# A change to a kernel

A Trainium2 kernel in raw Bass for eight cores. Each change is traced through the code before it is run; then its result is given, and at the end why.

## The inputs

From the reference program:

~~~python
kernel_name = 'mk_adaln_d1_jaxref_r8_9c6698'
~~~

The reference program's inputs, by name, type and shape, before any split over the cores:

~~~text
L0_attn_x: float32 [8, 1024, 128]
L0_attn_W_qk: float32 [128, 1024]
L0_attn_b_qk: float32 [1024]
L0_attn_W_v: float32 [128, 512]
L0_attn_b_v: float32 [512]
L0_attn_W_out: float32 [512, 128]
L0_attn_b_out: float32 [128]
L0_attn_ln_gamma: float32 [128]
L0_attn_ln_beta: float32 [128]
L0_ffn_W_lin: float32 [128, 128]
L0_ffn_b_lin: float32 [128]
L0_ffn_gate_w: float32 [8, 128]
L0_ffn_left: float32 [8, 128, 4]
L0_ffn_right: float32 [8, 4, 128]
L0_c: float32 [8, 128]
L0_wmod: float32 [128, 768]
~~~

## The kernel

This version passes the check below. Parts that the changes do not touch are left out, as marked.

~~~python
from contextlib import ExitStack
import concourse.bass as bass
from concourse import mybir
ALU = mybir.AluOpType
ACT = mybir.ActivationFunctionType
AX = mybir.AxisListType.X
F32 = mybir.dt.float32
F32R = mybir.dt.float32r
U32 = mybir.dt.uint32
I32 = mybir.dt.int32
P = 128
BANK = 512
N_CORES = 8
LN_EPS = 1e-5
RSQRT2 = 2 ** -0.5
GATE_FLOOR = 0.25
RSQRT_BITS = float(0x5F3759DF)
RSQRT_UNIT = 0.7235409043083311
RSQRT_FACTORS = [(-0.6537130386005559, 0.8935266390693527), (-3.069275774888926, 2.7565011067560543)]
STAGES = 8
def wait(eng, sem, value):
    if value > 0:
        eng.wait_ge(sem, value)
class Steps:
    def __init__(self, eng, sem):
        self.eng, self.sem, self.n = eng, sem, 0
    def did(self, instruction):
        self.n += 1
        return instruction.then_inc(self.sem, 1)
    def settle(self, n=None):
        self.eng.wait_ge(self.sem, self.n if n is None else n)
def build_adaln(nc, x, w_qk, b_qk, w_v, b_v, w_out, vectors, w_fused, right, c_col, wmod, out):
    S, D = x.shape
    H, DH = 8, w_v.shape[1] // 8
    E, R, _ = right.shape
    PAIRS = H // 2
    HALVES = S // BANK
    JT = S // P
    IT = BANK // P
    ER = E * R
    MODS = wmod.shape[1] // D
    SCALE = DH ** -0.5
    FW = D + E + ER
    SA, CA, GA, SB, CB, GB = range(MODS)
    UNITS = [(0, 0), (0, 1)] + [(p, 0) for p in range(1, PAIRS)] + [(p, 1) for p in range(1, PAIRS)]
    NU = len(UNITS)
    LAST = NU - 1
    STEPS = NU * JT
    GROUPS = STEPS // 2
    FINISHED = [max(n for n, (_, half) in enumerate(UNITS) if half == q) for q in range(HALVES)]
    FIRST = [min(n for n, (_, half) in enumerate(UNITS) if half == q) for q in range(HALVES)]
    LEAD = JT + 3
    RING = 8
    POOL_LAST = JT - 3
    ROW_ORDER = list(range(0, JT, 2)) + list(range(1, JT, 2))
    LATER = [(1, 0), (1, 1), (1, 2), (2, 0), (2, 1), (2, 2), (3, 0), (3, 1), (3, 2), (1, 3), (2, 3), (3, 3)]
    EARLY = 2
    BETWEEN = {3: 4, 5: 5, 7: 6, 9: 7, 13: 9, 17: 10, 21: 11}
    BEHIND = {0: 2, 1: 3, 11: 8}
    assert D == P and 2 * DH == P and JT == 2 * IT and ER * IT == P and HALVES == 2
    with ExitStack() as ctx:
        def sb(name, shape, dt=F32):
            return ctx.enter_context(nc.sbuf_tensor(name, shape, dt))
        def sem(name):
            return ctx.enter_context(nc.semaphore(name))
        psum = ctx.enter_context(nc.psum_tensor("psum", [P, 8, BANK], F32))
        ps_rows, ps_rows2 = psum[:, 0:2, :], psum[:, 4:6, :]
        ps_o, ps_misc = psum[:, 6, :], psum[:, 7, :]
        x_banks = [psum[:, 2, :], psum[:, 3, :]], [psum[:, 0, :], psum[:, 1, :]]
        late_mods = psum[:, 2, :]
        first_max = psum[:, 6, :]
        f_banks = [[psum[:, 0, :], psum[:, 1, :]], [psum[:, 3, :], psum[:, 4, :]]]
        small = psum[:, 0, 0:8 * IT]
        y_late = [psum[:, 3, :], psum[:, 4, :]]
        late_den = ps_misc[:, 0:2 * IT]
        tw_bank = psum[:, 5, 0:P]
        warm_bank = psum[:, 5, :]
        def scores(j):
            return psum[:, 2 + j % 2 * 2:4 + j % 2 * 2, :]
        def v_bank(j):
            return psum[:, (2 if j < IT else 6) + j % 2, :]
        def qk_bank(p, k):
            return psum[:, 4 + k, :] if p == 0 else psum[:, 6 + k, :] if (p, k) in LATER[:EARLY] else ps_misc
        def rows_banks(r):
            return ps_rows2 if r < LEAD and r % 2 == 1 else ps_rows
        def row_at(r):
            n, i = divmod(r, JT)
            return n, ROW_ORDER[i]
        def h2_bank(q, i):
            return ps_misc[:, i * 2 * P:(i + 1) * 2 * P] if q == 0 else f_banks[1][i][:, 0:2 * P]
        def y_tile(q, k):
            return psum[:, 1 + q, k * P:(k + 1) * P]
        def tiles_at(q):
            return slice(q * IT, (q + 1) * IT)
# ... lines 95 to 97 left out
        W = H * P + H * DH
# ... lines 99 to 107 left out
        prob_sum = [sb(f"prob_sum{i}", [P, 2 * BANK]) for i in range(2)]
# ... lines 109 to 120 left out
        ones = sb("ones", [P, DH])
# ... lines 122 to 128 left out
        N_COLS = 5
# ... lines 130 to 132 left out
        right_bd, rightb = sb("right_bd", [P, IT, D]), sb("rightb", [P, IT, D])
        iota_u = sb("iota_u", [P, IT, E], U32)
        res = sb("res", [P, JT, D])
        shift_bias = sb("shift_bias", [P, E + ER])
        late_rden = sb("late_rden", [P, 2 * IT])
        def lora_bank(q, i):
            return ps_o[:, i * 2 * P:(i + 1) * 2 * P] if q == 0 else psum[:, 2 - i, 0:2 * P]
        def as_tiles(bank):
            return bank.rearrange("p (t d) -> p t d", d=D)
        class Norm:
            def __init__(self, name, tiles):
                self.st = sb(f"{name}_st", [P, tiles, 6])
                self.mv = sb(f"{name}_mv", [P, tiles, 2])
                self.ve, self.rt, self.rs = (sb(f"{name}_{n}", [P, tiles]) for n in ("ve", "rt", "rs"))
                self.tiles, self.last = tiles, 0
# ... lines 148 to 152 left out
                def take(n, *shape, dt=F32):
                    return sb(f"{n}_{q}", [P, *shape], dt)[:]
# ... lines 155 to 166 left out
        ff = [FeedForward(q) for q in range(HALVES)]
        def over_tiles(ap, n=IT):
            return ap.unsqueeze(1).broadcast_to([P, n, ap.shape[-1]])
        def tokens_at(q):
            return slice(q * BANK, (q + 1) * BANK)
# ... lines 172 to 178 left out
        silu_exp, silu_made, mod_mm, mod_made, cols_made, bc_turned, bc_made, res_made = (sem(n) for n in (
            "silu_exp", "silu_made", "mod_mm", "mod_made", "cols_made", "bc_turned", "bc_made", "res_made"))
# ... lines 181 to 189 left out
        cols_mm, exp_done, weighed, summed, late_summed = (sem(n) for n in (
            "cols_mm", "exp_done", "weighed", "summed", "late_summed"))
        den_mm, den_copied, rden_made, o_copied, o_made, out_mm, y_added, dve_own = (sem(n) for n in (
            "den_mm", "den_copied", "rden_made", "o_copied", "o_made", "out_mm", "y_added", "dve_own"))
        y_rest_made, shift_mm, y_turned, x2_made, x2b_made, xn2_made, h2_turned, h2_made, fused_mm, fused_read = (sem(n) for n in (
            "y_rest_made", "shift_mm", "y_turned", "x2_made", "x2b_made", "xn2_made", "h2_turned", "h2_made", "fused_mm", "fused_read"))
        logits_made, router_exp_made, tw_made, tw_turned, twT_made, lora_mm, center_mm, root_made, part_made, early_made, out_made, stored = (sem(n) for n in (
            "logits_made", "router_exp_made", "tw_made", "tw_turned", "twT_made", "lora_mm", "center_mm", "root_made", "part_made", "early_made", "out_made", "stored"))
        x_tiles = x.rearrange("(p t) d -> p t d", p=P)
        out_tiles = out.rearrange("(p t) d -> p t d", p=P)
        W_PARTS = [slice(0, 2 * P), slice(H * P, W), slice(2 * P, H * P)]
        def head_rows(head):
            return slice(head * DH, (head + 1) * DH)
        def bias(p, k):
            return (bias_k, bias_q)[k % 2][:, p:p + 1]
        def high(p, k):
            return (k_hi, q_hi)[k % 2][:, p, tokens_at(k // 2)]
        def low(p, k):
            return (k_lo, q_lo)[k % 2][:, p, tokens_at(k // 2)]
        def weights(w, p, k):
            at = (2 * p + k % 2) * P
            return w[:, at:at + P]
        def stage_pairs(engine, at, landed):
            to, of = (w[:, at].rearrange("p (g n) -> p g n", n=2 * P) for w in (w_stage, w_qk))
            for here, there, n in ((0, DH, P), (P, 0, DH), (P + DH, 3 * DH, DH)):
                engine.dma_start(to[:, :, here:here + n], of[:, :, there:there + n]).then_inc(landed, 16)
        def qk_at(p, k):
            return k + 1 if p == 0 else 5 + LATER.index((p, k))
        def later(p, k):
            return LATER.index((p, k)) + 1
        def m_at(n):
            return 0 if n < 1 else (n + 1) // 2 * 32
        def sums_before(j):
            n, t = divmod(j, JT)
            return (late_summed, t - POOL_LAST) if n == LAST and t > POOL_LAST else (summed, n * (JT - 1) + max(t, 1))
        block = ctx.enter_context(nc.Block())
        @block.sync
        def _(sp):
            sp.dma_start(x_sb[:, tiles_at(0), :], x_tiles[:, tiles_at(0), :]).then_inc(x_landed[0], 16)
            sp.dma_start(x_sb[:, tiles_at(1), :], x_tiles[:, tiles_at(1), :]).then_inc(x_landed[1], 16)
            sp.dma_start(wmod_sb[:], wmod).then_inc(wmod_landed, 16)
            sp.dma_start(w_stage[:, W_PARTS[1]], w_v).then_inc(wv_landed, 16)
            sp.dma_start(wo_sb[:], w_out.rearrange("(g p) n -> p g n", p=P)).then_inc(wo_landed, 16)
            sp.dma_start(bv_sb[:], b_v).then_inc(wo_landed, 16)
            sp.dma_start(vecs[:], vectors).then_inc(vecs_landed, 16)
            stage_pairs(sp, W_PARTS[2], wrest_landed)
            sp.dma_start(wf[:], w_fused).then_inc(wf_landed, 16)
            sp.wait_ge(right_zeroed, 1)
            for k in range(IT):
                sp.dma_start(right_bd[k * ER:(k + 1) * ER, k, :], right.rearrange("e r o -> (e r) o")).then_inc(right_landed, 16)
            def maxima(n):
                wait(sp, mT_made, n)
                wait(sp, cols_mm, (n - 1) * JT)
                wait(sp, rows_zeroed, 2)
                for head in range(2):
                    sp.dma_start(m_rows[n % 2][head * DH:head * DH + 1, :].rearrange("o (t n) -> o t n", n=P).bitcast(F32),
                                 mT[n % 2][head * IT:(head + 1) * IT, :].bitcast(F32)).then_inc(m_landed[n % 2], 16)
            def store(q):
                for i in range(2):
                    wait(sp, *((early_made, 1) if q == 0 else (out_made, 2 + i * 2)))
                    at = slice(q * IT + i * 2, q * IT + i * 2 + 2)
                    sp.dma_start(out_tiles[:, at, :], ff[q].x2b[:, i * 2:i * 2 + 2, :]).then_inc(stored, 16)
            for n in range(1, NU):
                maxima(n)
            for q in range(HALVES):
                store(q)
            sp.wait_ge(stored, 16 * 2 * HALVES)
        @block.gpsimd
        def _(pool):
            G = nc.gpsimd
            own = Steps(pool, pool_own)
            own.did(G.memset(ident[:], 0.0))
# ... lines 262 to 266 left out
            for head in range(2):
                G.memset(minus[head * DH:head * DH + 1, :].bitcast(F32), -1.0).then_inc(minus_made, 1)
            wait(pool, minus_made, 2)
            for m in m_rows:
                G.memset(m[:].bitcast(F32), 0.0).then_inc(rows_zeroed, 1)
            G.memset(right_bd[:], 0.0).then_inc(right_zeroed, 1)
            def weights_low(i):
                at = W_PARTS[i]
                wait(pool, w_hi_made, i + 1)
                G.tensor_tensor(w_lo[:, at], w_stage[:, at], w_hi[:, at].bitcast(F32), ALU.subtract).then_inc(w_lo_made, 1)
            def first_low(i):
                p, k = (0, i) if i < 4 else LATER[i - 4]
                wait(pool, full_made, i + 1)
                if i < 4:
                    wait(pool, first_hi_made[k], 1)
                G.tensor_tensor(low(p, k), firsts[i], high(p, k).bitcast(F32), ALU.subtract).then_inc(first_lo_made, 1)
            for i in range(2):
                weights_low(i)
            wait(pool, h_made, 2)
            wait(pool, h_hi_made, 2)
            G.tensor_tensor(h_lo[:, tokens_at(1)], h_raw[:, tokens_at(1)], h_hi[:, tokens_at(1)].bitcast(F32), ALU.subtract).then_inc(h_lo_made[1], 1)
            for i in range(2):
# ... lines 289 to 293 left out
            def normalize(n):
                wait(pool, o_copied, n + 1)
                wait(pool, rden_made, (n + 1) * IT)
                wait(pool, out_mm, n)
                G.tensor_tensor(oT[:], o_sb[:], rden[:], ALU.mult).then_inc(o_made, 1)
            def residual(i):
                q, part = divmod(i, 3)
                at = tiles_at(q)
                if part == 0:
                    wait(pool, bc_made, 2)
                    wait(pool, xn1st_made if q == 0 else xn2nd_made, IT)
                    own.did(G.tensor_tensor(res[:, at, :], xn[:, at, :], over_tiles(bc[:, 1, :]), ALU.mult))
                elif part == 1:
                    own.settle()
                    own.did(G.tensor_tensor(res[:, at, :], res[:, at, :], x_sb[:, at, :], ALU.add))
                else:
                    own.settle()
                    G.tensor_tensor(res[:, at, :], res[:, at, :], over_tiles(bc[:, 2, :]), ALU.add).then_inc(res_made, 1)
            def add_bias(q):
                wait(pool, x2_made, (q + 1) * IT)
                wait(pool, bc_used, 2)
                wait(pool, root_made, 1)
                G.tensor_tensor(ff[q].x2b, ff[q].x2, over_tiles(bc[:, 4, :]), ALU.add).then_inc(x2b_made, 1)
            def sum_step(n, t):
                total = prob_sum[n % 2][:]
                if t == 1:
                    wait(pool, den_mm, n - 1)
                wait(pool, exp_done, n * JT + t + 1)
                if t > 1:
                    wait(pool, summed, n * (JT - 1) + t - 1)
                so_far = probs[n * JT % RING][:] if t == 1 else total
                G.tensor_tensor(total, so_far, probs[(n * JT + t) % RING][:], ALU.add).then_inc(summed, 1)
            for n in range(NU):
                if n >= 2:
                    normalize(n - 2)
                for t in range(1, JT if n < LAST else POOL_LAST + 1):
                    sum_step(n, t)
                    if 4 <= n <= 6 and t == 4:
                        residual(n - 4)
            for i in range(3, 6):
                residual(i)
            add_bias(1)
            pool.wait_ge(part_made, IT)
            pool.wait_ge(tw_made, 2)
            G.tensor_tensor(ff[0].x2b, ff[0].x2b, ff[0].yn, ALU.add).then_inc(early_made, 1)
        @block.scalar
        def _(act):
            A = nc.scalar
            act.dma_start(cT[:], c_col).then_inc(c_landed, 16)
            stage_pairs(act, W_PARTS[0], wqk_landed)
            for to, of, first in ((bias_k, 1, 0), (bias_k, 0, 1), (bias_q, 0, 0), (bias_q, 1, 1)):
                act.dma_start(to[head_rows(first), :], b_qk[head_rows(of), first::2], allow_slow_non_contiguous=True).then_inc(bias_landed, 16)
            act.wait_ge(c_landed, 16)
            A.activation(sig[:], cT[:], ACT.Exp, scale=-1.0).then_inc(silu_exp, 1)
            def split_w(i):
                A.copy(w_hi[:, W_PARTS[i]], w_stage[:, W_PARTS[i]]).then_inc(w_hi_made, 1)
            def h_high(q):
                wait(act, x_turned, q + 1)
                wait(act, mod_made, 1)
                A.activation(h_hi[:, tokens_at(q)], x_banks[0][q], ACT.Identity, scale=modT[:, CA:CA + 1], bias=modT[:, SA:SA + 1]).then_inc(h_hi_made, 1)
            def first_high(k):
                wait(act, qk_mm, qk_at(0, k))
                A.activation(high(0, k), qk_bank(0, k), ACT.Identity, bias=bias(0, k)).then_inc(first_hi_made[k], 1)
            def full(i):
                p, k = (0, i) if i < 4 else LATER[i - 4]
                wait(act, qk_mm, qk_at(p, k))
                if i == 1:
                    wait(act, first_hi_made[1], 1)
                A.activation(firsts[i], qk_bank(p, k), ACT.Identity, bias=bias(p, k)).then_inc(full_made, 1)
            def make_high(i):
                p, k = LATER[i]
                wait(act, qk_mm, qk_at(p, k))
                A.activation(high(p, k), qk_bank(p, k), ACT.Identity, bias=bias(p, k)).then_inc(hi_made, 1)
            def v_copy(j):
                wait(act, v_mm, j + 1)
                A.copy(v[:, j, :], v_bank(j)).then_inc(v_made, 1)
            def factors_copy(i):
                wait(act, bc_turned, i + 1)
                some = slice(0, IT) if i == 0 else slice(IT, N_COLS)
                A.copy(bc[:, some, :], as_tiles(ps_misc[:, 0:(some.stop - some.start) * D])).then_inc(bc_made, 1)
            def o_copy(n):
                wait(act, weighed, (n + 1) * JT)
                wait(act, o_made, n)
                A.copy(o_sb[:], ps_o).then_inc(o_copied, 1)
            def den_copy(n):
                wait(act, den_mm, n + 1)
                wait(act, rden_made, n * IT)
                A.copy(den_sb[:], ps_misc).then_inc(den_copied, 1)
            def h2_copy(q, i):
                wait(act, h2_turned, 2 if q == 0 else i + 3)
                A.copy(ff[q].h2T[:, i * 2 * P:(i + 1) * 2 * P], h2_bank(q, i)).then_inc(h2_made, 1)
            def router_exp(q):
                wait(act, logits_made, q + 1)
                A.activation(ff[q].ex, ff[q].lg, ACT.Exp).then_inc(router_exp_made, 1)
            def weighted_copy(q):
                wait(act, tw_turned, q + 1)
                A.copy(ff[q].twT, tw_bank).then_inc(twT_made, 1)
            def exp_step(j):
                if j >= RING:
                    wait(act, weighed, j - RING + 1)
                    wait(act, *sums_before(j - RING))
                elif j >= 4:
                    wait(act, first_lo_made, min(2 * (j - 3), 4 + EARLY))
                wait(act, cols_mm, j + 1)
                A.activation(probs[j % RING][:], scores(j).rearrange("p k n -> p (k n)"), ACT.Exp, scale=SCALE).then_inc(exp_done, 1)
# ... lines 399 to 440 left out
                    make_high(BEHIND[g])
                if (n, part) == (LAST, 1):
                    for i in range(2):
                        h2_copy(0, i)
            def output_part():
                wait(act, lora_mm, 2)
                wait(act, fused_read, IT)
                for t in range(IT):
                    A.activation(ff[0].yn[:, t, :], as_tiles(lora_bank(0, t // 2))[:, t % 2, :], ACT.Identity,
                                 scale=ff[0].rrs[:, t:t + 1]).then_inc(part_made, 1)
            router_exp(0)
            act.wait_ge(y_turned, 2 * IT)
            A.copy(ff[1].yn, as_tiles(psum[:, 2, :])).then_inc(y_rest_made, 1)
            o_copy(LAST)
            weighted_copy(0)
            output_part()
            for i in range(2):
                h2_copy(1, i)
            router_exp(1)
            weighted_copy(1)
        @block.vector
        def _(dve):
            V = nc.vector
            own = Steps(dve, dve_own)
            def moments(norm, tiles, first=0, n=IT):
                for k in range(n):
                    own.did(V.bn_stats(norm.st[:, first + k, :], tiles[:, k, :]))
# ... lines 468 to 536 left out
            def make_h(q):
                wait(dve, x_turned, q + 1)
                wait(dve, mod_made, 1)
                V.tensor_scalar(h_raw[:, tokens_at(q)], x_banks[1][q], modT[:, CA:CA + 1], modT[:, SA:SA + 1], ALU.mult, ALU.add).then_inc(h_made, 1)
            def first_high(k):
                wait(dve, qk_mm, qk_at(0, k))
                V.tensor_scalar(high(0, k), qk_bank(0, k), bias(0, k), None, ALU.add).then_inc(first_hi_made[k], 1)
# ... lines 544 to 569 left out
            def gated_weights():
                dve.wait_ge(bc_made, 2)
                dve.wait_ge(wf_landed, 16)
                dve.wait_ge(right_landed, 16 * IT)
                own.did(V.tensor_tensor(wfb[:, 0:D], wf[:, 0:D], bc[:, 3, :], ALU.mult))
                own.did(V.tensor_copy(wfb[:, D:FW], wf[:, D:FW]))
                own.settle()
                V.tensor_tensor(rightb[:], right_bd[:], over_tiles(bc[:, 3, :]), ALU.mult).then_inc(bc_used, 1)
            def scaled_weights():
                dve.wait_ge(shift_mm, 1)
                own.did(V.tensor_copy(shift_bias[:], ps_misc[:, D:FW]))
                own.did(V.tensor_tensor(bc[:, 4, :], ps_misc[:, 0:D], bc[:, 4, :], ALU.add))
                own.settle()
                V.tensor_scalar(wfb[:], wfb[:], modT[:, CB:CB + 1], None, ALU.mult).then_inc(bc_used, 1)
            def centred_weights():
                dve.wait_ge(center_mm, 1)
                V.scalar_tensor_tensor(out=wfb[:], in0=ps_misc[:, 0:FW], scalar=-1.0 / D, in1=wfb[:], op0=ALU.mult, op1=ALU.add).then_inc(bc_used, 1)
            def make_low(i):
                p, k = LATER[i]
                wait(dve, hi_made, i + 1)
                V.scalar_tensor_tensor(out=low(p, k), in0=qk_bank(p, k), scalar=bias(p, k), in1=high(p, k).bitcast(F32),
                                       op0=ALU.add, op1=ALU.subtract).then_inc(lo_made, 1)
            def row_max(r):
                n, i = row_at(r)
                wait(dve, rows_mm, r + 1)
                if i == 0:
                    wait(dve, mx_made, n)
                V.tensor_reduce(mx2[:, i % 2, :, i // 2], rows_banks(r), AX, ALU.max).then_inc(rows_max, 1)
                if i == JT - 1:
                    wait(dve, rows_max, r + 1)
                    wait(dve, max_turned, n)
                    V.tensor_tensor(mx[:].rearrange("p (h t) -> p h t", t=IT), mx2[:, 0], mx2[:, 1], ALU.max).then_inc(mx_made, 1)
            def max_rows(n):
                wait(dve, max_turned, n + 1)
                wait(dve, m_landed[n % 2], m_at(n - 2))
                V.tensor_copy(mT[n % 2][:], ps_misc[0:2 * IT, 0:P]).then_inc(mT_made, 1)
            def reciprocal(n, i):
                wait(dve, den_copied, n + 1)
                if i == 0:
                    wait(dve, o_made, n)
                at = slice(i * P, (i + 1) * P)
                V.reciprocal(rden[:, at], den_sb[:, at]).then_inc(rden_made, 1)
            def normalize(n):
                wait(dve, o_copied, n + 1)
                wait(dve, rden_made, (n + 1) * IT)
                wait(dve, out_mm, n)
                V.tensor_tensor(oT[:], o_sb[:], rden[:], ALU.mult).then_inc(o_made, 1)
            def add_y(n):
                half = UNITS[n][1]
                y = y_acc[:, tokens_at(half)]
                wait(dve, out_mm, n + 1)
                wait(dve, y_added, n)
                if n == FIRST[half]:
                    V.tensor_scalar(y, ps_misc, y_bias[:], None, ALU.add).then_inc(y_added, 1)
                else:
                    V.tensor_tensor(y, ps_misc, y, ALU.add).then_inc(y_added, 1)
            def late_sum(t, at):
                j, total = LAST * JT + t, prob_sum[LAST % 2]
                wait(dve, exp_done, j + 1)
                wait(dve, *sums_before(j - 1))
                V.tensor_tensor(total[:, at], total[:, at], probs[j % RING][:, at], ALU.add).then_inc(late_summed, 1)
            def late_y(k, head):
                y, i = ff[1].yn[:, k, :], 2 * k + head
                if head == 0 and k == 0:
                    wait(dve, out_mm, NU)
                    wait(dve, y_rest_made, 1)
                own.did(V.scalar_tensor_tensor(out=y, in0=y_late[head][:, k * P:(k + 1) * P], scalar=late_rden[:, i:i + 1],
                                               in1=y, op0=ALU.mult, op1=ALU.add))
            def y_at(q, k):
                return y_tile(0, k) if q == 0 else ff[1].yn[:, k, :]
            def x2_at(q, k):
                return y_tile(0, k) if q == 0 else ff[1].x2[:, k, :]
            def y_moments(q, k):
                if q == 0:
                    wait(dve, y_turned, IT)
                own.did(V.bn_stats(norm_y[q].st[:, k, :], y_at(q, k)))
            def y_norm(q):
                c, norm = ff[q], norm_y[q]
                for stage in range(STAGES):
                    (inverse_std_psum if q == 0 else inverse_std)(norm, stage)
                    if 1 <= stage <= IT:
                        k = stage - 1
                        own.did(V.scalar_tensor_tensor(out=y_at(q, k), in0=y_at(q, k),
                                                       scalar=norm.mv[:, k, 0:1], in1=bc[:, 0, :], op0=ALU.subtract, op1=ALU.mult))
                own.settle()
                wait(dve, res_made, q + 1)
                for i in range(IT + 1):
                    if i < IT:
                        V.scalar_tensor_tensor(out=x2_at(q, i), in0=y_at(q, i), scalar=norm.rs[:, i:i + 1],
                                               in1=res[:, q * IT + i, :], op0=ALU.mult, op1=ALU.add).then_inc(x2_made, 1)
                    if i >= 1:
                        wait(dve, x2_made, q * IT + i)
                        own.did(V.bn_stats(norm_2[q].st[:, i - 1, :], x2_at(q, i - 1)))
            def x2_norm(q):
                c, norm = ff[q], norm_2[q]
                for stage in range(STAGES):
                    (inverse_std_psum if q == 0 else inverse_std)(norm, stage)
                    if 1 <= stage <= IT and q == 0:
                        k = stage - 1
                        V.tensor_scalar(c.yn[:, k, :], x2_at(q, k), norm.mv[:, k, 0:1], None, ALU.subtract).then_inc(xn2_made, 1)
                    if stage == IT + 1 and q == 0:
                        own.did(V.tensor_tensor(c.x2b, as_tiles(psum[:, 1, :]), over_tiles(bc[:, 4, :]), ALU.add))
                own.settle()
                if q == 1:
                    dve.wait_ge(root_made, 1)
            def read_router(q, t):
                c, i, k = ff[q], t // 2, t % 2
                wait(dve, fused_mm, q * 2 + i + 1)
                own.did(V.scalar_tensor_tensor(out=c.lt[:, t, :], in0=f_tile(f_banks[q][i], k)[:, D:FW], scalar=norm_2[q].rs[:, t:t + 1],
                                               in1=shift_bias[:], op0=ALU.mult, op1=ALU.add))
            def read_linear(q, t):
                c, i, k = ff[q], t // 2, t % 2
                if q == 1:
                    wait(dve, x2b_made, 1)
                V.scalar_tensor_tensor(out=c.x2b[:, t, :], in0=f_tile(f_banks[q][i], k)[:, 0:D], scalar=norm_2[q].rs[:, t:t + 1],
                                       in1=c.x2b[:, t, :], op0=ALU.mult, op1=ALU.add).then_inc(fused_read, 1)
            def logits(q):
                c = ff[q]
                own.settle()
                for k in range(IT):
                    own.did(V.max(c.top[:, k, :], c.lt[:, k, 0:E]))
                own.settle()
                V.tensor_tensor(c.lg, c.lt[:, :, 0:E], c.top[:, :, 0:1].broadcast_to([P, IT, E]), ALU.subtract).then_inc(logits_made, 1)
            def route(q):
                c = ff[q]
                for k in range(IT):
                    own.did(V.max_index(c.topi[:, k, :], c.top[:, k, :], c.lt[:, k, 0:E]))
                own.settle()
                own.did(V.tensor_tensor(c.sel0, iota_u[:], c.topi[:, :, 0:1].broadcast_to([P, IT, E]), ALU.is_equal))
                own.did(V.tensor_tensor(c.sel1, iota_u[:], c.topi[:, :, 1:2].broadcast_to([P, IT, E]), ALU.is_equal))
                own.settle()
                own.did(V.tensor_tensor(c.sel0, c.sel0, c.sel1, ALU.add))
                own.settle()
                wait(dve, router_exp_made, q + 1)
                own.did(V.tensor_tensor(c.sel0, c.sel0, c.ex, ALU.mult))
                chosen = own.n
                own.did(V.tensor_reduce(c.rsm, c.ex, AX, ALU.add))
                own.settle(chosen)
                V.tensor_tensor(c.tw.rearrange("p (t e r) -> p t e r", t=IT, r=R), c.lt[:, :, E:E + ER].rearrange("p t (e r) -> p t e r", r=R),
                                c.sel0.unsqueeze(3).broadcast_to([P, IT, E, R]), ALU.mult).then_inc(tw_made, 1)
            def read_rest(q):
                own.settle()
                own.did(V.reciprocal(ff[q].rrs, ff[q].rsm))
                for t in range(IT):
                    read_linear(q, t)
            def output(i):
                q, c = 1, ff[1]
                own.settle()
                wait(dve, lora_mm, i + 3)
                wait(dve, fused_read, (q + 1) * IT)
                for k in range(2):
                    t = i * 2 + k
                    V.scalar_tensor_tensor(out=c.x2b[:, t, :], in0=as_tiles(lora_bank(q, i))[:, k, :], scalar=c.rrs[:, t:t + 1],
                                           in1=c.x2b[:, t, :], op0=ALU.mult, op1=ALU.add).then_inc(out_made, 1)
            make_h(0)
            wait(dve, h_made, 1)
            wait(dve, h_hi_made, 1)
            V.tensor_tensor(h_lo[:, tokens_at(0)], h_raw[:, tokens_at(0)], h_hi[:, tokens_at(0)].bitcast(F32), ALU.subtract).then_inc(h_lo_made[0], 1)
            make_h(1)
            dve.wait_ge(bias_landed, 64)
# ... lines 730 to 777 left out
                    normalize(LAST - 1)
                if (n, part) == (LAST, 2):
                    add_y(LAST - 2)
                    for k in range(IT):
                        read_router(0, k)
                    logits(0)
            for t in range(POOL_LAST + 1, JT - 1):
                late_sum(t, slice(0, 2 * BANK))
            add_y(LAST - 1)
            for head in range(2):
                late_sum(JT - 1, slice(head * BANK, (head + 1) * BANK))
            route(0)
            read_rest(0)
            wait(dve, den_mm, LAST + 1)
            own.did(V.reciprocal(late_rden[:], late_den))
            own.settle()
            marks = []
            for i in range(IT + 2):
                if i < IT:
                    late_y(i, 0)
                    marks.append([own.n])
                if 1 <= i <= IT:
                    own.settle(marks[i - 1][0])
                    late_y(i - 1, 1)
                    marks[i - 1].append(own.n)
                if i >= 2:
                    own.settle(marks[i - 2][1])
                    y_moments(1, i - 2)
            y_norm(1)
            x2_norm(1)
            for k in range(IT):
                read_router(1, k)
            logits(1)
            route(1)
            read_rest(1)
            for i in range(2):
                output(i)
        @block.tensor
        def _(pe):
            T = nc.tensor
            def x_turn(q):
                for k in range(IT):
                    wait(pe, xn1st_made if q == 0 else xn2nd_made, k + 1)
                    for banks in x_banks:
                        mm = T.transpose(banks[q][:, k * P:(k + 1) * P], xn[:, q * IT + k, :], ident[:])
                mm.then_inc(x_turned, 1)
            def qk_begin(p, k):
                bank, toks = qk_bank(p, k), tokens_at(k // 2)
                T.matmul(bank, weights(w_hi, p, k), h_hi[:, toks], start=True, stop=False)
                T.matmul(bank, weights(w_lo, p, k), h_hi[:, toks], start=False, stop=False)
            def qk_end(p, k):
                if p == 0:
                    wait(pe, h_lo_made[k // 2], 1)
                T.matmul(qk_bank(p, k), weights(w_hi, p, k), h_lo[:, tokens_at(k // 2)], start=False, stop=True).then_inc(qk_mm, 1)
            def qk_product(i):
                wait(pe, w_lo_made, 3)
                qk_begin(*LATER[i])
                qk_end(*LATER[i])
            def v_product(j):
                bank, at, toks = v_bank(j), W_PARTS[1], slice(j * P, (j + 1) * P)
                T.matmul(bank, h_hi[:, toks], w_hi[:, at], start=True, stop=False)
                T.matmul(bank, h_hi[:, toks], w_lo[:, at], start=False, stop=False)
                T.matmul(bank, h_lo[:, toks], w_hi[:, at], start=False, stop=True).then_inc(v_mm, 1)
            def high_there(p, k):
                wait(pe, *((first_hi_made[k], 1) if p == 0 else (hi_made, later(p, k))))
            def low_there(p, k):
                if p == 0 or later(p, k) <= EARLY:
                    wait(pe, first_lo_made, k + 1 if p == 0 else 4 + later(p, k))
                else:
                    wait(pe, lo_made, later(p, k) - EARLY)
# ... lines 848 to 861 left out
            def turn_max(n):
                wait(pe, mx_made, n + 1)
                T.transpose(ps_misc[0:2 * IT, 0:P], mx[:], ident[:]).then_inc(max_turned, 1)
            def turn_first_max():
                wait(pe, mx_made, 1)
                for i in range(2 * IT):
                    row = i // IT * DH
                    mm = T.matmul(first_max[row:row + 1, i % IT * P:(i % IT + 1) * P], mx[:, i:i + 1], ident[:], start=True, stop=True)
                mm.then_inc(max_turned, 1)
            def columns(j):
# ... lines 872 to 890 left out
                for head in range(2):
                    at = head_rows(head)
                    mm = T.matmul(banks[:, head, :], minus[at, :], m_rows[n % 2][at, :], start=False, stop=True)
                mm.then_inc(cols_mm, 1)
            def weigh(j):
                n, t = divmod(j, JT)
                if t == 0:
                    wait(pe, o_copied, n)
                wait(pe, exp_done, j + 1)
                for head in range(2):
                    h = 2 * UNITS[n][0] + head
                    mm = T.matmul(ps_o[head * DH:(head + 1) * DH, :], v[:, t, h * DH:(h + 1) * DH],
                                  probs[j % RING][:, head * BANK:(head + 1) * BANK], start=(t == 0), stop=(t == JT - 1))
                mm.then_inc(weighed, 1)
            def denominators(n):
                wait(pe, *sums_before(n * JT + JT - 1))
                for head in range(2):
                    mm = T.matmul(ps_misc[head * DH:(head + 1) * DH, :], ones[:], prob_sum[n % 2][:, head * BANK:(head + 1) * BANK],
                                  start=True, stop=True)
                mm.then_inc(den_mm, 1)
            def project(n):
                wait(pe, o_made, n + 1)
                T.matmul(ps_misc, wo_sb[:, UNITS[n][0], :], oT[:], start=True, stop=True).then_inc(out_mm, 1)
            def late_denominators():
                for head in range(2):
                    wait(pe, late_summed, JT - 1 - POOL_LAST + head)
                    for k in range(IT):
                        at, i = head * BANK + k * P, 2 * k + head
                        mm = T.matmul(late_den[:, i:i + 1], prob_sum[LAST % 2][:, at:at + P], ones[:, 0:1], start=True, stop=True)
                mm.then_inc(den_mm, 1)
            def late_project():
                wait(pe, o_copied, NU)
                for k in range(IT):
                    for head in range(2):
                        at = head_rows(head)
                        mm = T.matmul(y_late[head][:, k * P:(k + 1) * P], o_sb[at, k * P:(k + 1) * P], wo_sb[at, UNITS[LAST][0], :], start=True, stop=True)
                mm.then_inc(out_mm, 1)
            def shift_product():
                wait(pe, bc_used, 1)
                T.matmul(ps_misc[:, 0:FW], modT[:, SB:SB + 1].broadcast_to([P, P]), wfb[:], start=True, stop=True).then_inc(shift_mm, 1)
            def center_product():
                T.matmul(ps_misc[:, 0:FW], ones[:, 0:1].broadcast_to([P, P]), wfb[:], start=True, stop=True).then_inc(center_mm, 1)
            def turn_factors(some):
                wait(pe, cols_made, 1)
                for k in some:
                    at = slice(k % IT * D, (k % IT + 1) * D)
                    mm = T.transpose(ps_misc[:, at], cols[:, k:k + 1].broadcast_to([P, P]), ident[:])
                mm.then_inc(bc_turned, 1)
            def y_turn(q, k):
                T.transpose(y_tile(q, k), y_acc[:, q * BANK + k * P:q * BANK + (k + 1) * P], ident[:]).then_inc(y_turned, 1)
            def h2_turn(q, i):
                for k in range(2):
                    wait(pe, xn2_made if q == 0 else x2_made, q * IT + i * 2 + k + 1)
                    mm = T.transpose(h2_bank(q, i)[:, k * P:(k + 1) * P], (ff[q].yn if q == 0 else ff[q].x2)[:, i * 2 + k, :], ident[:])
                mm.then_inc(h2_turned, 1)
            def fused(q, i):
                wait(pe, bc_used, 3)
                wait(pe, h2_made, q * 2 + i + 1)
                for k in range(2):
                    at = slice((i * 2 + k) * P, (i * 2 + k + 1) * P)
                    mm = T.matmul(f_tile(f_banks[q][i], k)[:, 0:FW], ff[q].h2T[:, at], wfb[:], start=True, stop=True)
                mm.then_inc(fused_mm, 1)
            def weighted_turn(q):
                wait(pe, tw_made, q + 1)
                T.transpose(tw_bank, ff[q].tw, ident[:]).then_inc(tw_turned, 1)
            def experts(q):
                wait(pe, twT_made, q + 1)
                for i in range(2):
                    T.matmul(lora_bank(q, i), ff[q].twT, rightb[:, i * 2:i * 2 + 2, :].rearrange("p t d -> p (t d)"),
                             start=True, stop=True).then_inc(lora_mm, 1)
            def keep_warm(bank, n):
                for _ in range(n):
                    T.matmul(bank, ident[:], over_tiles(ident[:]), start=True, stop=True)
            pe.wait_ge(ident_made, 1)
            keep_warm(f_banks[0][0], 4)
            pe.wait_ge(wmod_landed, 16)
            pe.wait_ge(silu_made, 1)
            def modulation(bank, first, n):
                for m in range(n):
                    mm = T.matmul(bank[:, m:m + 1], wmod_sb[:, (first + m) * D:(first + m + 1) * D], sig[:], start=True, stop=True)
                mm.then_inc(mod_mm, 1)
            modulation(ps_misc, SA, 2)
            for q in range(HALVES):
# ... lines 974 to 1022 left out
            for g in range(GROUPS):
# ... lines 1024 to 1088 left out
                if g in BEHIND:
                    if g == 1:
                        pe.wait_ge(lo_made, 1)
                    if g > 1:
                        pe.wait_ge(bc_made, 1)
                    qk_product(BEHIND[g])
                if part == 2 and n < LAST:
# ... lines 1096 to 1109 left out
                    project(LAST - 1)
            weigh(STEPS - 2)
            pe.wait_ge(y_added, LAST)
            for k in range(IT):
                y_turn(1, k)
            weigh(STEPS - 1)
            late_denominators()
            late_project()
            weighted_turn(0)
            experts(0)
            keep_warm(warm_bank, 5)
            for i in range(2):
                h2_turn(1, i)
            for i in range(2):
                fused(1, i)
            keep_warm(warm_bank, 3)
            weighted_turn(1)
            pe.wait_ge(y_rest_made, 1)
            pe.wait_ge(fused_read, IT)
            experts(1)
F_STRIDE = 256
def f_tile(bank, k):
    return bank[:, k * F_STRIDE:(k + 1) * F_STRIDE]
def kernel(L0_attn_x, L0_attn_W_qk, L0_attn_b_qk, L0_attn_W_v, L0_attn_b_v, L0_attn_W_out, L0_attn_b_out,
# ... lines 1134 to 1140 left out
    def head_columns(w):
        w = np.moveaxis(w, -1, -2)
        return np.concatenate([w[..., h, ::(1 if h % 2 == 0 else -1), :].reshape(*w.shape[:-3], 2 * d) for h in range(heads)], -1)
# ... lines 1144 to 1161 left out
    for name in ("x", "w_qk", "b_qk", "w_v", "b_v", "w_out", "vectors", "w_fused", "right", "c_col", "wmod"):
        a = in_maps[0][f"in_{name}"]
        args.append(nc.dram_tensor(f"in_{name}", a.shape, mybir.dt.from_np(a.dtype), kind="ExternalInput").ap())
    args.append(nc.dram_tensor("out", x.shape[1:], F32, kind="ExternalOutput").ap())
# ... lines 1166 to 1169 left out
~~~

## The check

Each version is built for the chip and then run in the instruction-level simulator with its race detector on. The run must end, and the outputs must be finite and agree with the reference within bounds. A version can fail by a data race, a semaphore race, a deadlock, NaN or inf, wrong values, a read of memory that it has not written, or a refusal by the build. The simulator fills memory that was never written with NaN and refuses most reads of bytes that still belong to an earlier tile.

## Change 1, to the kernel above

~~~diff
--- before.py
+++ after.py
@@ -72,7 +72,7 @@
         f_banks = [[psum[:, 0, :], psum[:, 1, :]], [psum[:, 3, :], psum[:, 4, :]]]
         small = psum[:, 0, 0:8 * IT]
         y_late = [psum[:, 3, :], psum[:, 4, :]]
-        late_den = ps_misc[:, 0:2 * IT]
+        late_den = [ps_misc[:, 0:IT], psum[:, 0, 0:IT]]
         tw_bank = psum[:, 5, 0:P]
         warm_bank = psum[:, 5, :]
         def scores(j):
@@ -136,7 +136,9 @@
         shift_bias = sb("shift_bias", [P, E + ER])
         late_rden = sb("late_rden", [P, 2 * IT])
         def lora_bank(q, i):
-            return ps_o[:, i * 2 * P:(i + 1) * 2 * P] if q == 0 else psum[:, 2 - i, 0:2 * P]
+            return ps_o[:, i * 2 * P:(i + 1) * 2 * P]
+        def lora_tile(t):
+            return psum[:, (2, 1, 0, 7)[t], 0:D]
         def as_tiles(bank):
             return bank.rearrange("p (t d) -> p t d", d=D)
         class Norm:
@@ -244,15 +246,14 @@
                 for head in range(2):
                     sp.dma_start(m_rows[n % 2][head * DH:head * DH + 1, :].rearrange("o (t n) -> o t n", n=P).bitcast(F32),
                                  mT[n % 2][head * IT:(head + 1) * IT, :].bitcast(F32)).then_inc(m_landed[n % 2], 16)
-            def store(q):
+            def store_second():
                 for i in range(2):
-                    wait(sp, *((early_made, 1) if q == 0 else (out_made, 2 + i * 2)))
-                    at = slice(q * IT + i * 2, q * IT + i * 2 + 2)
-                    sp.dma_start(out_tiles[:, at, :], ff[q].x2b[:, i * 2:i * 2 + 2, :]).then_inc(stored, 16)
+                    wait(sp, out_made, 2 + i * 2)
+                    at = slice(IT + i * 2, IT + i * 2 + 2)
+                    sp.dma_start(out_tiles[:, at, :], ff[1].x2b[:, i * 2:i * 2 + 2, :]).then_inc(stored, 16)
             for n in range(1, NU):
                 maxima(n)
-            for q in range(HALVES):
-                store(q)
+            store_second()
             sp.wait_ge(stored, 16 * 2 * HALVES)
         @block.gpsimd
         def _(pool):
@@ -300,7 +301,7 @@
                 q, part = divmod(i, 3)
                 at = tiles_at(q)
                 if part == 0:
-                    wait(pool, bc_made, 2)
+                    wait(pool, bc_made, 1)
                     wait(pool, xn1st_made if q == 0 else xn2nd_made, IT)
                     own.did(G.tensor_tensor(res[:, at, :], xn[:, at, :], over_tiles(bc[:, 1, :]), ALU.mult))
                 elif part == 1:
@@ -328,10 +329,11 @@
                     normalize(n - 2)
                 for t in range(1, JT if n < LAST else POOL_LAST + 1):
                     sum_step(n, t)
+                    if n == 3 and t in (2, 5):
+                        residual(t // 5)
                     if 4 <= n <= 6 and t == 4:
-                        residual(n - 4)
-            for i in range(3, 6):
-                residual(i)
+                        residual(n - 2)
+            residual(5)
             add_bias(1)
             pool.wait_ge(part_made, IT)
             pool.wait_ge(tw_made, 2)
@@ -458,6 +460,9 @@
                 h2_copy(1, i)
             router_exp(1)
             weighted_copy(1)
+            act.wait_ge(early_made, 1)
+            for i in range(2):
+                act.dma_start(out_tiles[:, i * 2:i * 2 + 2, :], ff[0].x2b[:, i * 2:i * 2 + 2, :]).then_inc(stored, 16)
         @block.vector
         def _(dve):
             V = nc.vector
@@ -629,7 +634,7 @@
                 wait(dve, *sums_before(j - 1))
                 V.tensor_tensor(total[:, at], total[:, at], probs[j % RING][:, at], ALU.add).then_inc(late_summed, 1)
             def late_y(k, head):
-                y, i = ff[1].yn[:, k, :], 2 * k + head
+                y, i = ff[1].yn[:, k, :], head * IT + k
                 if head == 0 and k == 0:
                     wait(dve, out_mm, NU)
                     wait(dve, y_rest_made, 1)
@@ -710,17 +715,16 @@
             def read_rest(q):
                 own.settle()
                 own.did(V.reciprocal(ff[q].rrs, ff[q].rsm))
-                for t in range(IT):
-                    read_linear(q, t)
-            def output(i):
+                if q == 1:
+                    for t in range(IT):
+                        read_linear(q, t)
+            def output(t):
                 q, c = 1, ff[1]
                 own.settle()
-                wait(dve, lora_mm, i + 3)
+                wait(dve, lora_mm, t + 3)
                 wait(dve, fused_read, (q + 1) * IT)
-                for k in range(2):
-                    t = i * 2 + k
-                    V.scalar_tensor_tensor(out=c.x2b[:, t, :], in0=as_tiles(lora_bank(q, i))[:, k, :], scalar=c.rrs[:, t:t + 1],
-                                           in1=c.x2b[:, t, :], op0=ALU.mult, op1=ALU.add).then_inc(out_made, 1)
+                V.scalar_tensor_tensor(out=c.x2b[:, t, :], in0=lora_tile(t), scalar=c.rrs[:, t:t + 1],
+                                       in1=c.x2b[:, t, :], op0=ALU.mult, op1=ALU.add).then_inc(out_made, 1)
             make_h(0)
             wait(dve, h_made, 1)
             wait(dve, h_hi_made, 1)
@@ -781,6 +785,8 @@
                     for k in range(IT):
                         read_router(0, k)
                     logits(0)
+                    for k in range(IT):
+                        read_linear(0, k)
             for t in range(POOL_LAST + 1, JT - 1):
                 late_sum(t, slice(0, 2 * BANK))
             add_y(LAST - 1)
@@ -788,21 +794,22 @@
                 late_sum(JT - 1, slice(head * BANK, (head + 1) * BANK))
             route(0)
             read_rest(0)
-            wait(dve, den_mm, LAST + 1)
-            own.did(V.reciprocal(late_rden[:], late_den))
-            own.settle()
+            def late_inverse(head):
+                wait(dve, den_mm, LAST + 1 + head)
+                own.did(V.reciprocal(late_rden[:, head * IT:(head + 1) * IT], late_den[head]))
+                own.settle()
+            late_inverse(0)
+            for k in range(IT):
+                late_y(k, 0)
+            late_inverse(1)
             marks = []
-            for i in range(IT + 2):
+            for i in range(IT + 1):
                 if i < IT:
-                    late_y(i, 0)
-                    marks.append([own.n])
-                if 1 <= i <= IT:
-                    own.settle(marks[i - 1][0])
-                    late_y(i - 1, 1)
-                    marks[i - 1].append(own.n)
-                if i >= 2:
-                    own.settle(marks[i - 2][1])
-                    y_moments(1, i - 2)
+                    late_y(i, 1)
+                    marks.append(own.n)
+                if i >= 1:
+                    own.settle(marks[i - 1])
+                    y_moments(1, i - 1)
             y_norm(1)
             x2_norm(1)
             for k in range(IT):
@@ -810,8 +817,8 @@
             logits(1)
             route(1)
             read_rest(1)
-            for i in range(2):
-                output(i)
+            for t in range(IT):
+                output(t)
         @block.tensor
         def _(pe):
             T = nc.tensor
@@ -911,12 +918,13 @@
             def project(n):
                 wait(pe, o_made, n + 1)
                 T.matmul(ps_misc, wo_sb[:, UNITS[n][0], :], oT[:], start=True, stop=True).then_inc(out_mm, 1)
-            def late_denominators():
-                for head in range(2):
-                    wait(pe, late_summed, JT - 1 - POOL_LAST + head)
-                    for k in range(IT):
-                        at, i = head * BANK + k * P, 2 * k + head
-                        mm = T.matmul(late_den[:, i:i + 1], prob_sum[LAST % 2][:, at:at + P], ones[:, 0:1], start=True, stop=True)
+            def late_denominators(head):
+                wait(pe, late_summed, JT - 1 - POOL_LAST + head)
+                if head == 1:
+                    wait(pe, fused_read, IT)
+                for k in range(IT):
+                    at = head * BANK + k * P
+                    mm = T.matmul(late_den[head][:, k:k + 1], prob_sum[LAST % 2][:, at:at + P], ones[:, 0:1], start=True, stop=True)
                 mm.then_inc(den_mm, 1)
             def late_project():
                 wait(pe, o_copied, NU)
@@ -955,9 +963,13 @@
                 T.transpose(tw_bank, ff[q].tw, ident[:]).then_inc(tw_turned, 1)
             def experts(q):
                 wait(pe, twT_made, q + 1)
-                for i in range(2):
-                    T.matmul(lora_bank(q, i), ff[q].twT, rightb[:, i * 2:i * 2 + 2, :].rearrange("p t d -> p (t d)"),
-                             start=True, stop=True).then_inc(lora_mm, 1)
+                if q == 0:
+                    for i in range(2):
+                        T.matmul(lora_bank(q, i), ff[q].twT, rightb[:, i * 2:i * 2 + 2, :].rearrange("p t d -> p (t d)"),
+                                 start=True, stop=True).then_inc(lora_mm, 1)
+                else:
+                    for t in range(IT):
+                        T.matmul(lora_tile(t), ff[q].twT, rightb[:, t, :], start=True, stop=True).then_inc(lora_mm, 1)
             def keep_warm(bank, n):
                 for _ in range(n):
                     T.matmul(bank, ident[:], over_tiles(ident[:]), start=True, stop=True)
@@ -1113,8 +1125,9 @@
             for k in range(IT):
                 y_turn(1, k)
             weigh(STEPS - 1)
-            late_denominators()
+            late_denominators(0)
             late_project()
+            late_denominators(1)
             weighted_turn(0)
             experts(0)
             keep_warm(warm_bank, 5)
~~~

### Trace

1. Hunks in order.
   - `late_den`: one slice of bank 7 becomes two, bank 7 columns 0:4 and bank 0 columns 0:4.
   - `lora_bank`/`lora_tile`: the second half's expert outputs go to banks 2, 1, 0, 7.
   - sync: `store(q)` becomes `store_second`. The first half's stores move to the scalar queue after `early_made`.
   - gpsimd: `residual` waits for `bc_made` 1. Parts 0 and 1 run in unit 3, parts 2 to 4 in units 4 to 6, part 5 at the end.
   - `late_y`: index is `head * IT + k`.
   - `read_rest`: `read_linear` remains for q == 1 only. `output` goes tile by tile.
   - vector: `read_linear(0, k)` moves up behind `logits(0)`. Reciprocals and `late_y` are split by head.
   - tensor: `late_denominators(head)` is split around `late_project`. `experts(1)` issues four matmuls.

2. `late_denominators(0)` waits for `late_summed` at JT-1-POOL_LAST = 7-5 = 2. The vector engine gives 1 from `late_sum(6, whole)`, 2 from head 0 and 3 from head 1. So head 0 sees its half complete, and head 1 waits for 3. Bank 7 was last read by `add_y(LAST - 1)`, and `y_added` LAST is waited for before `y_turn(1, k)`. Both fit.

3. Does `late_den[1]` in bank 0 meet a live reader? Bank 0 holds `f_banks[0][0]`, read by `read_router(0)` and `read_linear(0)`. `if head == 1: wait(pe, fused_read, IT)` needs four `read_linear(0, t)`, now issued in unit LAST part 2, before the late sums. No cycle arises: `fused_mm` 1 and 2 come from matmuls already needed by `read_router`. The bodies using `small` are left out; they serve the first half's norms, whose results `read_linear(0)` already uses.

4. `late_project` now precedes the wait for `late_summed` 3. It writes banks 3 and 4, formerly score banks. `wait(pe, o_copied, NU)` stands, and `o_copy(LAST)` waits for `weighed` NU*JT, which needs every `exp_done`. The last exps are therefore complete, and this closes.

5. Vector side: `late_inverse(0)` waits for `den_mm` 8, then four `late_y(k, 0)` wait for `out_mm` 8 and `y_rest_made`. `late_inverse(1)` waits for `den_mm` 9; nothing the tensor queue needs before that depends on a later vector result. Its `own.settle()` covers the `late_y(k, 0)` writes before `late_y(k, 1)` reads them. Column k of head h lands at h*4+k in `late_rden`, matching the new index. `y_moments` settles on `marks[i - 1]`. All consistent.

6. `experts(1)` banks. Bank 2 is read by the scalar copy, closed by `y_rest_made`. Bank 1 is closed by `fused_read` IT. Banks 0 and 7 were read by `late_inverse`, which the vector queue finishes before `tw_made` 2, hence before `twT_made` 2. `lora_mm` counts 2 from the first half, then 3, 4, 5, 6; `output(t)` waits for t+3 = 3..6. Writer and reader of successive tiles use different banks.

7. `residual` reads `bc[:, 1, :]` and `bc[:, 2, :]`. `factors_copy(0)` fills columns 0:IT = 0..3 and gives `bc_made` 1, so 1 is enough. Part 1 begins with `own.settle()` after part 0, and part 2 likewise. `res_made` reaches 1 at unit 4 and 2 at `residual(5)`. `add_bias(1)` reads column 4 and waits for `bc_used` 2, which follows the vector engine's `bc_made` 2. Closed.

8. Stores: scalar gives 2x16 and sync 2x16, and only the full 64 is waited for. `early_made` orders the scalar DMAs behind the last write of `ff[0].x2b`. Fine.

9. Moved `read_linear(0)`. It accumulates into `ff[0].x2b`, initialised in `x2_norm(0)` and settled there; `logits(0)` also settles. What else did its old place provide? Before, `read_rest(0)` issued `own.did(V.reciprocal(ff[q].rrs, ff[q].rsm))` and then four `read_linear`, each incrementing `fused_read`. Thus `fused_read` >= 4 came after the reciprocal in the vector engine's in-order queue. Now `fused_read` reaches 4 before `late_sum`, before `route(0)`, and before the reciprocal.

10. Who reads `ff[0].rrs`? The scalar engine does, in `output_part`: `wait(act, lora_mm, 2)`, `wait(act, fused_read, IT)`, then `scale=ff[0].rrs[:, t:t + 1]`. The second wait no longer covers the reciprocal. Does the first?
    - `lora_mm` 2 comes from `experts(0)`, which waits for `twT_made` 1.
    - `twT_made` 1 comes from `weighted_copy(0)`, behind `tw_turned` 1.
    - `weighted_turn(0)` waits for `tw_made` 1, the last instruction of `route(0)`.
    - The reciprocal is issued after that instruction and increments only `dve_own`.

11. Could another path carry the order? Scalar waits ahead of `output_part` are `logits_made` 1, `y_turned`, `weighed`, `tw_turned` 1. The tensor queue ahead of `experts(0)` waits for `late_summed` 3 and `fused_read` 4, both vector events before `route(0)`, and `o_copied`, a scalar event. Signals after the reciprocal, such as the next `x2_made` or `tw_made` 2, are not waited for by either queue before `output_part`. The printed code uses `dve_own` only through `own.settle()` on the vector engine. No edge orders the write of `rrs` before the scalar read.

12. In time, the reciprocal is tiny and the scalar path runs through a transpose, a copy and two matmuls, so values would probably be right. Engines synchronise only through semaphores, though, as the Trainium skill's architecture overview states, so this remains an unordered write and read of the same SBUF bytes. The reciprocal also starts only after a settle on the reduce; a late one would leave unwritten bytes for the scalar engine.

13. Weighing. Banks, counters, stores and residual waits all close. The one open place is `ff[0].rrs`: written by the vector reciprocal, read as scale by the scalar engine, its former cover `fused_read` now raised too early. The absence of an edge holds on every schedule, so the race detector should report it. Deadlock and wrong values have no support in the printed lines. The forecast is a data race on `rrs` of the first half.

Verdict before the run: it fails with a data race (chance of passing: 6 in 100).

### Result

The version failed with a data race.

~~~text
RaceCondition: Single-core race (core 0)
READ(rrs_0) without proper synchronization with prior op WRITE(rrs_0) which is DVE instruction #269, but this READ is only synchronized with DVE instructions through #268.
Prior Instruction I-1275 : DVE Reciprocal wait:S[dve_own]>=109 out=[dt.float32@rrs_0_set:[[4, 128], [1, 4]]] in=[dt.float32@rsm_0_set:[[4, 128], [1, 4]]]  update:S[dve_own]++1
Current Instruction I-747 : ACT Activation wait:S[fused_read]>=4 out=[dt.float32@yn_0_set:[[512, 128], [1, 128]]] in=[dt.float32@psum_set+3072:[[4096, 128], [1, 128]], 0, dt.float32@rrs_0_set:[[4, 128], [1, 1]], 0] func=ActivationFunctionType.Identity  update:S[part_made]++1
~~~

## Trying a fix

Steps 9 to 12 found it: DVE #269 is the reciprocal writing `rrs_0`, while the activation waiting for `fused_read` 4 is covered only through #268, the product giving `tw_made`. Issuing the reciprocal before that product restores cover and keeps `read_linear(0, k)` early.

~~~diff
--- before.py
+++ after.py
@@ -708,12 +708,11 @@
                 wait(dve, router_exp_made, q + 1)
                 own.did(V.tensor_tensor(c.sel0, c.sel0, c.ex, ALU.mult))
-                chosen = own.n
                 own.did(V.tensor_reduce(c.rsm, c.ex, AX, ALU.add))
-                own.settle(chosen)
+                own.settle()
+                own.did(V.reciprocal(c.rrs, c.rsm))
                 V.tensor_tensor(c.tw.rearrange("p (t e r) -> p t e r", t=IT, r=R), c.lt[:, :, E:E + ER].rearrange("p t (e r) -> p t e r", r=R),
                                 c.sel0.unsqueeze(3).broadcast_to([P, IT, E, R]), ALU.mult).then_inc(tw_made, 1)
             def read_rest(q):
                 own.settle()
-                own.did(V.reciprocal(ff[q].rrs, ff[q].rsm))
                 if q == 1:
                     for t in range(IT):
~~~

The full settle covers both `sel0` and `rsm`. The reciprocal then precedes the instruction giving `tw_made`, whose chain through `tw_turned`, `twT_made` and `lora_mm` reaches `output_part`. For the second half, `output` still settles before reading `rrs`. The number of `dve_own` increments is unchanged and no cross-engine wait is added. The remaining risk is a second race that stood behind this one, perhaps at left-out lines; a pass is likely. Chance of passing: 88 in 100.

The patched version passed the check.

The pass confirms that putting the reciprocal under the cover of `tw_made` was what the check lacked, and that the check finds no second fault behind it; the patched version was not run on a chip. The patch cures the fault and leaves `read_linear(0, k)` early. It gives up some overlap: in both halves the product giving `tw_made` now also waits for the sum in `rsm` and queues behind the reciprocal. Neither edit was tested alone.

## Why change 1 failed

The deciding rule, that engines synchronise only through semaphores, is from the Trainium skill's architecture overview. Before the change, `fused_read` at IT protected the scale operand, because the four `read_linear` followed the reciprocal on the in-order vector queue. A chip is exposed too: a late reciprocal would give the scalar engine stale bytes. How likely that is was not measured.

The trace in hindsight. Steps 9 to 11 decided it: the old cover by `fused_read`, the alternative path ending at `tw_made` 1, and the absence of any other edge.

Step 11 has two incomplete lists. The first is: "Scalar waits ahead of `output_part` are `logits_made` 1, `y_turned`, `weighed`, `tw_turned` 1". `o_copy(LAST)` also waits for `o_made` at LAST = 7. That count comes from `normalize(LAST - 1)`, before the reciprocal. The list for the tensor queue omits `pe.wait_ge(y_added, LAST)`, whose last count comes from `add_y(LAST - 1)`, also before the reciprocal. The conclusion stands.

Step 3 left the users of `small` to unprinted bodies. Step 12's "values would probably be right" is a guess, not run. The patched version keeps the bank, store and residual changes, so its pass settles the doubt of step 3 under the check. It does not settle the guess of step 12, since the race is gone from that version.

To carry over. When work that increments a semaphore is moved ahead of another instruction on its queue, list every wait on that semaphore and check whether it also covered that instruction's writes or reads against another engine. Here `fused_read` silently covered the reciprocal as well as the reads it names.
